# A change to a kernel

A Trainium2 kernel in Tile for eight cores. Each change is traced through the code before it is run; then its result is given, and at the end why.

## The inputs

From the reference program:

~~~python
kernel_name = 'mk_seq_postln_d1_jaxref_r4_5de41b'
~~~

The reference program's inputs, by name, type and shape, before any split over the cores:

~~~text
L0_attn_embedded: bfloat16 [8, 512, 256]
L0_attn_Wq: bfloat16 [256, 256]
L0_attn_bq: bfloat16 [256]
L0_attn_Wk: bfloat16 [256, 256]
L0_attn_bk: bfloat16 [256]
L0_attn_Wv: bfloat16 [256, 256]
L0_attn_bv: bfloat16 [256]
L0_attn_gamma: bfloat16 [256]
L0_attn_beta: bfloat16 [256]
L0_ffn_w1_w: bfloat16 [1024, 256]
L0_ffn_w1_s: bfloat16 [1024]
L0_ffn_w2_w: bfloat16 [1024, 256]
L0_ffn_w2_s: bfloat16 [1024]
L0_ffn_h1_w: bfloat16 [1024, 1024]
L0_ffn_h1_s: bfloat16 [1024]
L0_ffn_h2_w: bfloat16 [1024, 1024]
L0_ffn_h2_s: bfloat16 [1024]
L0_ffn_w3_w: bfloat16 [256, 1024]
L0_ffn_w3_s: bfloat16 [256]
~~~

## The kernel

This version passes the check below.

~~~python
import concourse.bass as bass
from concourse import mybir
from concourse.masks import make_identity
BF = mybir.dt.bfloat16
F32 = mybir.dt.float32
ACT = mybir.ActivationFunctionType
ALU = mybir.AluOpType
AX = mybir.AxisListType
def input_shard_spec():
    return {"L0_attn_embedded": (("core_a", "core_b", "hbm"), None, None)}
def kernel(tc, ins, outs):
    nc = tc.nc
    out = outs[0]
    x_d = ins["L0_attn_embedded"][0]
    SC = 1.0 / float(512.0 ** 0.5)
    EPS = 1e-5
    from contextlib import ExitStack
    with ExitStack() as es:
        cp = es.enter_context(tc.sbuf_pool(name="consts", bufs=1))
        wp = es.enter_context(tc.sbuf_pool(name="weights", bufs=1))
        ap_ = es.enter_context(tc.sbuf_pool(name="acts", bufs=1))
        pp = es.enter_context(tc.sbuf_pool(name="probs", bufs=4))
        tp = es.enter_context(tc.sbuf_pool(name="tmp", bufs=2))
        ps_s = es.enter_context(tc.psum_pool(name="ps_s", bufs=3))
        ps_t = es.enter_context(tc.psum_pool(name="ps_t", bufs=3))
        ps_a = es.enter_context(tc.psum_pool(name="ps_a", bufs=1))
        ps_m = es.enter_context(tc.psum_pool(name="ps_m", bufs=1))
        ET = mybir.EngineType
        es.enter_context(tc.manual_schedule(engines={ET.PE, ET.Activation, ET.DVE, ET.Pool, ET.SP}))
        wz = cp.tile([128, 512], BF, name="wz")
        nc.vector.memset(wz[:], 0.0)
        def warm(n=1):
            wm = ps_m.tile([128, 256], F32, name="mm")
            for _ in range(n):
                nc.tensor.matmul(wm[:], wz[:, 0:128], wz[:, 0:256], start=True, stop=True)
        warm(18)
        wqP = wp.tile([128, 2, 16, 32], BF, name="wqP")
        wkP = wp.tile([128, 2, 16, 32], BF, name="wkP")
        nc.gpsimd.memset(wqP[:], 0.0)
        nc.vector.memset(wkP[:], 0.0)
        def wload(name, d, rows, cols):
            t = wp.tile([128, cols // 128, rows], BF, name=name)
            nc.sync.dma_start_transpose(out=t[:], in_=d)
            return t
        xT = wload("xT", x_d, 512, 256)
        wqT = wload("wqT", ins["L0_attn_Wq"][:, :], 256, 256)
        wkT = wload("wkT", ins["L0_attn_Wk"][:, :], 256, 256)
        wvT = wload("wvT", ins["L0_attn_Wv"][:, :], 256, 256)
        w1T = wload("w1T", ins["L0_ffn_w1_w"][:, :], 1024, 256)
        w2T = wload("w2T", ins["L0_ffn_w2_w"][:, :], 1024, 256)
        h1T = wload("h1T", ins["L0_ffn_h1_w"][:, :], 1024, 1024)
        h2T = wload("h2T", ins["L0_ffn_h2_w"][:, :], 1024, 1024)
        w3T = wload("w3T", ins["L0_ffn_w3_w"][:, :], 256, 1024)
        brow = cp.tile([1, 2, 16, 32], BF, name="brow")
        nc.vector.memset(brow[:], 0.0)
        nc.vector.memset(brow[:, 1, :, 16:17], 1.0)
        nc.scalar.dma_start(out=brow[:, 0, :, 0:16], in_=ins["L0_attn_bq"][:].rearrange("(o h d) -> o h d", o=1, d=16))
        nc.scalar.dma_start(out=brow[:, 1, :, 0:16], in_=ins["L0_attn_bk"][:].rearrange("(o h d) -> o h d", o=1, d=16))
        bvr = cp.tile([1, 256], BF, name="bvr")
        nc.scalar.dma_start(out=bvr[:], in_=ins["L0_attn_bv"][:].rearrange("(o c) -> o c", o=1))
        or1 = cp.tile([1, 128], BF, name="or1")
        nc.vector.memset(or1[:], 1.0)
        x_sb = ap_.tile([128, 4, 256], BF, name="x_sb")
        nc.gpsimd.dma_start(out=x_sb[:], in_=x_d.rearrange("(t p) c -> p t c", p=128))
        scr = cp.tile([16, 128], BF, name="scr")
        s1r = cp.tile([128, 1024], BF, name="s1r")
        s2r = cp.tile([128, 1024], BF, name="s2r")
        nc.gpsimd.dma_start(out=s1r[:], in_=ins["L0_ffn_w1_s"][:].partition_broadcast(128))
        nc.gpsimd.dma_start(out=s2r[:], in_=ins["L0_ffn_w2_s"][:].partition_broadcast(128))
        for i, n in enumerate(["h1_s", "h2_s"]):
            nc.gpsimd.dma_start(out=scr[8 * i:8 * i + 8, :], in_=ins["L0_ffn_" + n][:].rearrange("(a b) -> a b", b=128))
        gam = cp.tile([128, 256], BF, name="gam")
        bet = cp.tile([128, 256], BF, name="bet")
        w3s = cp.tile([128, 256], BF, name="w3s")
        nc.gpsimd.dma_start(out=gam[:], in_=ins["L0_attn_gamma"][:].partition_broadcast(128))
        nc.gpsimd.dma_start(out=bet[:], in_=ins["L0_attn_beta"][:].partition_broadcast(128))
        nc.gpsimd.dma_start(out=w3s[:], in_=ins["L0_ffn_w3_s"][:].partition_broadcast(128))
        ident = cp.tile([128, 128], BF, name="ident")
        make_identity(nc, ident[:])
        one1 = cp.tile([1, 1], BF, name="one1")
        nc.vector.memset(one1[:], 1.0)
        mps = [cp.tile([128, 4, 32], BF, name="mpad%d" % i) for i in range(4)]
        for m_ in mps:
            nc.vector.memset(m_[:], 0.0)
        vone = cp.tile([128, 32], BF, name="vone")
        nc.vector.memset(vone[:], 0.0)
        nc.vector.memset(vone[:, 16:17], 1.0)
        mhalf = cp.tile([128, 1], F32, name="mhalf")
        nc.vector.memset(mhalf[:], -0.5)
        def padw(P_, T_, eng):
            o, i = P_[:, :, :, 0:16], T_[:].rearrange("p a (h d) -> p a h d", d=16)
            if eng is nc.scalar:
                eng.copy(o, i)
            else:
                eng.tensor_copy(o, i)
        bps = ps_m.tile([128, 8], F32, name="mm")
        for j in range(2):
            for g in range(4):
                nc.tensor.matmul(bps[:, 4 * j + g:4 * j + g + 1],
                                 brow[:, j, 4 * g:4 * g + 4, :].rearrange("p h d -> p (h d)"), one1[:],
                                 start=True, stop=True)
        bcol = cp.tile([128, 8], F32, name="bcol")
        nc.vector.tensor_copy(bcol[:], bps[:])
        scol = cp.tile([128, 16], F32, name="scol")
        def mk_scol():
            sps = ps_m.tile([128, 16], BF, name="mm")
            nc.tensor.transpose(sps[:], scr[:], ident[0:16, 0:16])
            nc.vector.tensor_copy(scol[:], sps[:])
        qT = ap_.tile([128, 4, 512], BF, name="qT")
        kT = ap_.tile([128, 4, 512], BF, name="kT")
        qA = ap_.tile([128, 4, 512], BF, name="qA")
        vF = ap_.tile([128, 4, 16, 32], BF, name="vF")
        vZ = ap_.tile([128, 4, 16, 32], BF, name="vZ")
        nc.gpsimd.memset(vF[:], 0.0)
        nc.gpsimd.memset(vF[:, :, :, 16:17], 1.0)
        nc.gpsimd.memset(vZ[:], 0.0)
        def proj_qk(dst, wP, j, g, pool, nm, eng):
            p = pool.tile([128, 512], F32, name=nm)
            for a in range(2):
                nc.tensor.matmul(p[:], wP[:, a, 4 * g:4 * g + 4, :].rearrange("p h d -> p (h d)"), xT[:, a, :],
                                 start=(a == 0), stop=(a == 1))
            bias = bcol[:, 4 * j + g:4 * j + g + 1]
            if eng is nc.scalar:
                nc.scalar.activation(dst[:, g, :], p[:], ACT.Identity, bias=bias)
            else:
                nc.vector.tensor_scalar(out=dst[:, g, :], in0=p[:], scalar1=bias, scalar2=None, op0=ALU.add)
        def proj_half(dst, wP, j, g, f):
            c = slice(256 * f, 256 * f + 256)
            p = ps_t.tile([128, 256], F32, name="st")
            for a in range(2):
                nc.tensor.matmul(p[:], wP[:, a, 4 * g:4 * g + 4, :].rearrange("p h d -> p (h d)"), xT[:, a, c],
                                 start=(a == 0), stop=(a == 1))
            nc.scalar.activation(dst[:, g, c], p[:], ACT.Identity, bias=bcol[:, 4 * j + g:4 * j + g + 1])
        def proj_v(kt):
            p = ps_t.tile([128, 256], F32, name="st")
            for a in range(2):
                nc.tensor.matmul(p[:], xT[:, a, kt * 128:(kt + 1) * 128], wvT[:, a, :], start=(a == 0), stop=False)
            nc.tensor.matmul(p[:], or1[:], bvr[:], start=False, stop=True)
            nc.scalar.copy(vF[:, kt, :, 0:16], p[:].rearrange("p (h d) -> p h d", d=16))
            nc.gpsimd.tensor_copy(vZ[:, kt, :, 0:16], vF[:, kt, :, 0:16])
        def s_head(u, hh):
            g, qt = divmod(u, 4)
            r = slice(32 * hh, 32 * hh + 32)
            s = ps_s.tile([128, 512], F32, name="s")
            nc.tensor.matmul(s[:], qT[r, g, qt * 128:(qt + 1) * 128], kT[r, g, :], start=True, stop=True)
            nc.vector.tensor_reduce(out=mps[u % 4][:, hh, 16:17], in_=s[:], axis=AX.X, op=ALU.max, negate=True)
        def q_part(u):
            g, qt = divmod(u, 4)
            c = slice(qt * 128, qt * 128 + 128)
            p = ps_m.tile([128, 128], F32, name="mm")
            nc.tensor.matmul(p[:], mps[u % 4][:].rearrange("p h d -> p (h d)"), ident[:], start=True, stop=False)
            nc.tensor.matmul(p[:], ident[:], qT[:, g, c], start=False, stop=True)
            nc.scalar.copy(qA[:, g, c], p[:])
        avs = [None] * 4
        Ps = {}
        def t_head(u, hh):
            g, qt = divmod(u, 4)
            c = slice(qt * 128, qt * 128 + 128)
            if hh == 0:
                Ps[u] = pp.tile([128, 4, 4, 128], BF, name="P")
            r = slice(32 * hh, 32 * hh + 32)
            st = ps_t.tile([128, 4, 128], F32, name="st")
            for kt in range(4):
                nc.tensor.matmul(st[:, kt, :], kT[r, g, kt * 128:(kt + 1) * 128], qA[r, g, c], start=True, stop=True)
            nc.scalar.activation(Ps[u][:, hh], st[:], ACT.Exp, scale=SC)
        Pms = {}
        def mask(u):
            g, qt = divmod(u, 4)
            Pms[u] = pp.tile([128, 4, 128], BF, name="Pm")
            nc.gpsimd.affine_select(out=Pms[u][:], in_=Ps[u][:, :, qt, :], pattern=[[0, 4], [-1, 128]],
                                    compare_op=ALU.is_ge, fill=0.0, base=0, channel_multiplier=1)
        def av_part(u):
            g, qt = divmod(u, 4)
            if qt == 0:
                avs[g] = ps_a.tile([128, 512], F32, name="av")
            av = avs[g]
            c = slice(qt * 128, qt * 128 + 128)
            P, Pm = Ps.pop(u), Pms.pop(u)
            mms = [(kt, "F" if kt > qt else "1", False) for kt in range(4)] + [(qt, "Z", True)]
            for n, (kt, w, masked) in enumerate(mms):
                for hh in range(4):
                    r = slice(32 * hh, 32 * hh + 32)
                    W = vone[:] if w == "1" else (vF if w == "F" else vZ)[:, kt, 4 * g + hh, :]
                    nc.tensor.matmul(av[r, c], W, Pm[:, hh, :] if masked else P[:, hh, kt, :],
                                     start=(n == 0), stop=(n == 4), skip_group_check=True)
        x1 = ap_.tile([128, 4, 256], BF, name="x1")
        x1T = ap_.tile([128, 2, 512], BF, name="x1T")
        xb = ap_.tile([128, 4, 256], F32, name="xb")
        def stats(src):
            st6 = tp.tile([128, 6], F32, name="st6")
            mv = tp.tile([128, 2], F32, name="mv")
            rs = tp.tile([128, 1], F32, name="rs")
            nc.vector.bn_stats(st6[:], src)
            nc.vector.bn_aggr(mv[:], st6[:])
            nc.vector.tensor_scalar(out=rs[:], in0=mv[:, 1:2], scalar1=EPS, scalar2=None, op0=ALU.add)
            nc.gpsimd.tensor_tensor(out=rs[:], in0=rs[:], in1=mhalf[:], op=ALU.pow)
            return mv, rs
        def z_steps(g):
            fast = g in (1, 3)
            T = {}
            def tr():
                T["zt"] = tp.tile([128, 16, 32], F32, name="zt")
                nc.vector.transpose(out=T["zt"][:], in_=avs[g][:].rearrange("p (t j) -> p j t", j=16))
            def rec():
                T["rd"] = tp.tile([128, 16, 1], F32, name="rd")
                nc.vector.reciprocal(T["rd"][:], T["zt"][:, :, 16:17])
            eng = nc.vector if fast else nc.gpsimd
            def mul():
                T["y"] = tp.tile([128, 16, 16], F32, name="y")
                eng.tensor_tensor(out=T["y"][:], in0=T["zt"][:, :, 0:16], in1=T["rd"][:].to_broadcast([128, 16, 16]), op=ALU.mult)
                T["yf"] = T["y"][:].rearrange("p j d -> p (j d)")
            def add():
                eng.tensor_tensor(out=T["yf"], in0=T["yf"], in1=x_sb[:, g, :], op=ALU.add)
            def mkstats(key, nm):
                def bn():
                    T["st6"] = tp.tile([128, 6], F32, name="st6")
                    nc.vector.bn_stats(T["st6"][:], T[key])
                def agg():
                    T["mv"] = tp.tile([128, 2], F32, name="mv")
                    nc.vector.bn_aggr(T["mv"][:], T["st6"][:])
                def rs():
                    T["rs"] = tp.tile([128, 1], F32, name="rs")
                    nc.vector.tensor_scalar(out=T["rs"][:], in0=T["mv"][:, 1:2], scalar1=EPS, scalar2=None, op0=ALU.add)
                    nc.gpsimd.tensor_tensor(out=T["rs"][:], in0=T["rs"][:], in1=mhalf[:], op=ALU.pow)
                def nmr():
                    T["nm"] = tp.tile([128, 1], F32, name="nm")
                    nc.vector.scalar_tensor_tensor(out=T["nm"][:], in0=T["mv"][:, 0:1], scalar=-1.0, in1=T["rs"][:],
                                                   op0=ALU.mult, op1=ALU.mult)
                return [bn, agg, rs] + ([nmr] if nm else [])
            def yn():
                T["yn"] = tp.tile([128, 256], F32, name="yn")
                T["ynf"] = T["yn"][:]
            def n1f():
                yn()
                nc.vector.scalar_tensor_tensor(out=T["ynf"], in0=T["yf"], scalar=T["mv"][:, 0:1], in1=gam[:],
                                               op0=ALU.subtract, op1=ALU.mult)
            def n2f():
                nc.vector.scalar_tensor_tensor(out=T["ynf"], in0=T["ynf"], scalar=T["rs"][:], in1=xb[:, g, :],
                                               op0=ALU.mult, op1=ALU.add)
            def n3f():
                nc.vector.tensor_scalar(out=x1[:, g, :], in0=T["ynf"], scalar1=T["mv"][:, 0:1], scalar2=T["rs"][:],
                                        op0=ALU.subtract, op1=ALU.mult)
            def n1s():
                yn()
                nc.scalar.activation(T["ynf"], T["yf"], ACT.Identity, bias=T["nm"][:], scale=T["rs"][:])
            def n2s():
                nc.gpsimd.tensor_tensor(out=T["ynf"], in0=T["ynf"], in1=gam[:], op=ALU.mult)
                nc.gpsimd.tensor_tensor(out=T["ynf"], in0=T["ynf"], in1=xb[:, g, :], op=ALU.add)
            def n3s():
                nc.scalar.activation(x1[:, g, :], T["ynf"], ACT.Identity, bias=T["nm"][:], scale=T["rs"][:])
            def pt():
                T["p"] = ps_m.tile([128, 2, 128], BF, name="mm")
                for a in range(2):
                    nc.tensor.transpose(T["p"][:, a, :], x1[:, g, a * 128:(a + 1) * 128], ident[:])
            def cp_():
                nc.scalar.copy(x1T[:, :, g * 128:(g + 1) * 128], T["p"][:])
            def nop():
                pass
            N = [nop]
            if fast:
                return ([tr, rec, mul, add] + mkstats("yf", False) + N + [n1f, n2f] + mkstats("ynf", False) + N * 2
                        + [n3f] + N * 3 + [pt, cp_])
            return ([tr, rec, mul, add] + N * 3 + mkstats("yf", True)[:3] + N + mkstats("yf", True)[3:] + N + [n1s, n2s] + N * 4
                    + mkstats("ynf", True)[:3] + N + mkstats("ynf", True)[3:] + N + [n3s] + N * 4 + [pt, cp_])
        hA = ap_.tile([128, 8, 512], BF, name="hA")
        hB = ap_.tile([128, 8, 512], BF, name="hB")
        mine = ap_.tile([128, 4, 256], BF, name="mine")
        w1S = wp.tile([128, 2, 1024], BF, name="w1S")
        w2S = wp.tile([128, 2, 1024], BF, name="w2S")
        def l1(tk, ots, pool, nm):
            w = tk.stop - tk.start
            n = len(ots)
            T = {}
            def mm():
                T["ab"] = pool.tile([128, 2, n, w], F32, name=nm)
                for j, W in enumerate((w1S, w2S)):
                    for i, ot in enumerate(ots):
                        for a in range(2):
                            nc.tensor.matmul(T["ab"][:, j, i, :], W[:, a, ot * 128:ot * 128 + 128], x1T[:, a, tk],
                                             start=(a == 0), stop=(a == 1))
            def act():
                T["t"] = tp.tile([128, n, w], F32, name="si", bufs=3)
                nc.scalar.activation(T["t"][:], T["ab"][:, 0], ACT.Tanh, scale=0.5)
                T["b"] = tp.tile([128, n, w], BF, name="sb", bufs=3)
                nc.scalar.activation(T["b"][:], T["ab"][:, 1], ACT.Copy, scale=0.5)
            def dve():
                T["u"] = tp.tile([128, n, w], BF, name="su", bufs=3)
                nc.vector.scalar_tensor_tensor(out=T["u"][:], in0=T["t"][:], scalar=1.0, in1=T["ab"][:, 0],
                                               op0=ALU.add, op1=ALU.mult)
            def pool_():
                nc.gpsimd.tensor_tensor(out=hA[:, ots[0]:ots[0] + n, tk], in0=T["u"][:], in1=T["b"][:], op=ALU.mult)
            return [mm, act, dve, pool_]
        def hid(f, src, W, dst, so, o2):
            tk = slice(f * 256, f * 256 + 256)
            p = ps_t.tile([128, 2, 256], F32, name="st")
            for i in range(2):
                ot = 2 * o2 + i
                for k in range(8):
                    nc.tensor.matmul(p[:, i, :], W[:, k, ot * 128:ot * 128 + 128], src[:, k, tk], start=(k == 0), stop=(k == 7))
            for i in range(2):
                ot = 2 * o2 + i
                nc.scalar.activation(dst[:, ot, tk], p[:, i, :], ACT.Gelu, scale=scol[:, so + ot:so + ot + 1])
        w3S = wp.tile([128, 8, 256], BF, name="w3S")
        def w3_mm(o, g, ks):
            if ks[0] == 0:
                nc.tensor.matmul(o[:], ident[:], x1[:, g, :], start=True, stop=False)
            for k in ks:
                nc.tensor.matmul(o[:], hA[:, k, g * 128:g * 128 + 128], w3S[:, k, :], start=False, stop=(k == 7))
        def w3_fin(os_, gs):
            st6 = [tp.tile([128, 6], F32, name="st6") for _ in gs]
            mv = [tp.tile([128, 2], F32, name="mv") for _ in gs]
            rs = [tp.tile([128, 1], F32, name="rs") for _ in gs]
            R = range(len(gs))
            for i in R:
                nc.vector.bn_stats(st6[i][:], os_[i][:])
            for i in R:
                nc.vector.bn_aggr(mv[i][:], st6[i][:])
            for i in R:
                nc.vector.tensor_scalar(out=rs[i][:], in0=mv[i][:, 1:2], scalar1=EPS, scalar2=None, op0=ALU.add)
            for i in R:
                nc.gpsimd.tensor_tensor(out=rs[i][:], in0=rs[i][:], in1=mhalf[:], op=ALU.pow)
            for i in R:
                nc.vector.tensor_scalar(out=mine[:, gs[i], :], in0=os_[i][:], scalar1=mv[i][:, 0:1], scalar2=rs[i][:],
                                        op0=ALU.subtract, op1=ALU.mult)
        every = ap_.tile([128, 8, 4, 256], BF, name="every")
        def send(g0, n):
            dst = every[:, :, g0:g0 + n, :]
            with tc.collective(replica_groups=[list(range(8))], shared_outs=[dst], sems=1) as cc:
                (recv,) = cc.sems
                cc.remote_dma_broadcast_einops(dst.rearrange("p r t c -> p r (t c)"),
                                               mine[:, g0:g0 + n, :].rearrange("p t c -> p (t c)"),
                                               remote_sem=recv, repeat="R p f -> S p R f")
                cc.wait_inc(recv, 16, acquire=[dst])
            for g in range(g0, g0 + n):
                nc.sync.dma_start(out=out[:, 128 * g:128 * g + 128, :].rearrange("r p c -> p r c"), in_=every[:, :, g, :])
        padw(wqP, wqT, nc.vector)
        padw(wkP, wkT, nc.scalar)
        proj_qk(qT, wqP, 0, 0, ps_s, "s", nc.scalar)
        proj_qk(kT, wkP, 1, 0, ps_t, "st", nc.vector)
        for hh in range(4):
            s_head(0, hh)
        proj_v(0)
        for hh in range(4):
            s_head(1, hh)
            if hh == 1:
                q_part(0)
                proj_v(1)
        s_head(2, 0)
        s_head(2, 1)
        later = [[] for _ in range(64 + 40)]
        for i, kt in ((0, 2), (2, 3)):
            later[i].append(lambda kt=kt: proj_v(kt))
        for i, g, d in ((1, 1, 1), (10, 2, 3), (24, 3, 3)):
            for n in range(4):
                dst, wP, j, f = (kT, wkP, 1, n) if n < 2 else (qT, wqP, 0, n - 2)
                later[i + d * n].append(lambda dst=dst, wP=wP, j=j, g=g, f=f: proj_half(dst, wP, j, g, f))
        later[22].append(mk_scol)
        for q in range(16):
            j, a, hf = q // 8, (q // 4) % 2, q % 4
            later[2 + 2 * q].append(lambda j=j, a=a, c=slice(256 * hf, 256 * hf + 256): nc.gpsimd.tensor_tensor(
                out=(w1S, w2S)[j][:, a, c], in0=(w1T, w2T)[j][:, a, c], in1=(s1r, s2r)[j][:, c], op=ALU.mult))
        for g in range(4):
            later[12 * g].append(lambda g=g: nc.gpsimd.tensor_tensor(
                out=xb[:, g, :], in0=x_sb[:, g, :], in1=bet[:], op=ALU.add))
        def fold3(k):
            nc.gpsimd.tensor_tensor(out=w3S[:, k, :], in0=w3T[:, k, :], in1=w3s[:], op=ALU.mult)
        zend = []
        for g in range(4):
            base = 4 * (4 * g + 5) + 1
            st = z_steps(g)
            if (base + len(st) - 2) % 4 == 3:
                st.insert(-2, lambda: None)
            for i, f in enumerate(st):
                later[base + i].append(f)
            zend.append(base + i)
        for g in range(2):
            for p in range(4):
                for i, f in enumerate(l1(slice(128 * g, 128 * g + 128), [2 * p, 2 * p + 1], ps_t, "st")):
                    later[zend[g] + 4 + 3 * p + i].append(f)
        assert len(later) > max(zend)
        for u in range(18):
            for h in range(4):
                si_ = 4 * u + h + 10
                if si_ < 64:
                    s_head(si_ // 4, si_ % 4)
                if u < 16:
                    t_head(u, h)
                if h == 0 and u + 1 < 16:
                    q_part(u + 1)
                if h == 0 and u > 1:
                    av_part(u - 2)
                if h == 3 and u < 16:
                    mask(u)
                for f in later[4 * u + h]:
                    f()
        last = zend[1] + 4 + 9 + 3 + 1
        for l in later[72:last]:
            for f in l:
                f()
        fl = [f for l in later[max(last, 72):] for f in l]
        def nxt(n):
            for _ in range(n):
                if fl:
                    fl.pop(0)()
        def l1b(o2):
            A, B = [l1(slice(256, 512), [2 * o2 + i], ps_s, "s") for i in range(2)]
            for a, b in zip(A, B):
                a()
                b()
        for o2 in range(4):
            hid(0, hA, h1T, hB, 0, o2)
            nxt(5 if o2 < 3 else 99)
        for k in range(8):
            fold3(k)
        l1b(0)
        for o2 in range(4):
            hid(0, hB, h2T, hA, 8, o2)
            if o2 < 3:
                l1b(o2 + 1)
        hid(1, hA, h1T, hB, 0, 0)
        oA = [ps_s.tile([128, 256], F32, name="s") for _ in range(2)]
        for t in range(2):
            w3_mm(oA[t], t, range(8))
        w3_fin(oA, [0, 1])
        send(0, 2)
        for o2 in range(1, 4):
            hid(1, hA, h1T, hB, 0, o2)
        for o2 in range(4):
            hid(1, hB, h2T, hA, 8, o2)
        oB = [ps_s.tile([128, 256], F32, name="s") for _ in range(2)]
        for t in range(2):
            w3_mm(oB[t], 2 + t, range(6))
        for t in range(2):
            w3_mm(oB[t], 2 + t, range(6, 8))
        w3_fin(oB, [2, 3])
        send(2, 1)
        send(3, 1)
~~~

## The check

Each version is built for the chip and then run in the instruction-level simulator with its race detector on. The run must end, and the outputs must be finite and agree with the reference within bounds. A version can fail by a data race, a semaphore race, a deadlock, NaN or inf, wrong values, a read of memory that it has not written, or a refusal by the build. The simulator fills memory that was never written with NaN and refuses most reads of bytes that still belong to an earlier tile. Tile gives a tile its slot at its first write; tiles of one tag take their slots in the order in which the code first writes them, while other ready work may be reordered; a deadlock over slots is found when the kernel is built.

## Change 1, to the kernel above

~~~diff
--- before.py
+++ after.py
@@ -61,20 +61,12 @@
         or1 = cp.tile([1, 128], BF, name="or1")
         nc.vector.memset(or1[:], 1.0)
         x_sb = ap_.tile([128, 4, 256], BF, name="x_sb")
-        nc.gpsimd.dma_start(out=x_sb[:], in_=x_d.rearrange("(t p) c -> p t c", p=128))
         scr = cp.tile([16, 128], BF, name="scr")
         s1r = cp.tile([128, 1024], BF, name="s1r")
         s2r = cp.tile([128, 1024], BF, name="s2r")
-        nc.gpsimd.dma_start(out=s1r[:], in_=ins["L0_ffn_w1_s"][:].partition_broadcast(128))
-        nc.gpsimd.dma_start(out=s2r[:], in_=ins["L0_ffn_w2_s"][:].partition_broadcast(128))
-        for i, n in enumerate(["h1_s", "h2_s"]):
-            nc.gpsimd.dma_start(out=scr[8 * i:8 * i + 8, :], in_=ins["L0_ffn_" + n][:].rearrange("(a b) -> a b", b=128))
         gam = cp.tile([128, 256], BF, name="gam")
         bet = cp.tile([128, 256], BF, name="bet")
         w3s = cp.tile([128, 256], BF, name="w3s")
-        nc.gpsimd.dma_start(out=gam[:], in_=ins["L0_attn_gamma"][:].partition_broadcast(128))
-        nc.gpsimd.dma_start(out=bet[:], in_=ins["L0_attn_beta"][:].partition_broadcast(128))
-        nc.gpsimd.dma_start(out=w3s[:], in_=ins["L0_ffn_w3_s"][:].partition_broadcast(128))
         ident = cp.tile([128, 128], BF, name="ident")
         make_identity(nc, ident[:])
         one1 = cp.tile([1, 1], BF, name="one1")
@@ -114,6 +106,14 @@
         nc.gpsimd.memset(vF[:], 0.0)
         nc.gpsimd.memset(vF[:, :, :, 16:17], 1.0)
         nc.gpsimd.memset(vZ[:], 0.0)
+        nc.gpsimd.dma_start(out=x_sb[:], in_=x_d.rearrange("(t p) c -> p t c", p=128))
+        nc.gpsimd.dma_start(out=s1r[:], in_=ins["L0_ffn_w1_s"][:].partition_broadcast(128))
+        nc.gpsimd.dma_start(out=s2r[:], in_=ins["L0_ffn_w2_s"][:].partition_broadcast(128))
+        for i, n in enumerate(["h1_s", "h2_s"]):
+            nc.gpsimd.dma_start(out=scr[8 * i:8 * i + 8, :], in_=ins["L0_ffn_" + n][:].rearrange("(a b) -> a b", b=128))
+        nc.gpsimd.dma_start(out=gam[:], in_=ins["L0_attn_gamma"][:].partition_broadcast(128))
+        nc.gpsimd.dma_start(out=bet[:], in_=ins["L0_attn_beta"][:].partition_broadcast(128))
+        nc.gpsimd.dma_start(out=w3s[:], in_=ins["L0_ffn_w3_s"][:].partition_broadcast(128))
         def proj_qk(dst, wP, j, g, pool, nm, eng):
             p = pool.tile([128, 512], F32, name=nm)
             for a in range(2):
@@ -163,6 +163,29 @@
             for kt in range(4):
                 nc.tensor.matmul(st[:, kt, :], kT[r, g, kt * 128:(kt + 1) * 128], qA[r, g, c], start=True, stop=True)
             nc.scalar.activation(Ps[u][:, hh], st[:], ACT.Exp, scale=SC)
+        def quad(si, u, hs):
+            tiles = []
+            for i in si:
+                uu, hh = divmod(i, 4)
+                g, qt = divmod(uu, 4)
+                r = slice(32 * hh, 32 * hh + 32)
+                s_ = ps_s.tile([128, 512], F32, name="s")
+                nc.tensor.matmul(s_[:], qT[r, g, qt * 128:(qt + 1) * 128], kT[r, g, :], start=True, stop=True)
+                tiles.append((uu, hh, s_))
+            if hs:
+                g, qt = divmod(u, 4)
+                c = slice(qt * 128, qt * 128 + 128)
+                if hs[0] == 0:
+                    Ps[u] = pp.tile([128, 4, 4, 128], BF, name="P")
+                sts = [ps_t.tile([128, 4, 128], F32, name="st") for _ in hs]
+                for kt in range(4):
+                    for hh, st in zip(hs, sts):
+                        r = slice(32 * hh, 32 * hh + 32)
+                        nc.tensor.matmul(st[:, kt, :], kT[r, g, kt * 128:(kt + 1) * 128], qA[r, g, c], start=True, stop=True)
+                for hh, st in zip(hs, sts):
+                    nc.scalar.activation(Ps[u][:, hh], st[:], ACT.Exp, scale=SC)
+            for uu, hh, s_ in tiles:
+                nc.vector.tensor_reduce(out=mps[uu % 4][:, hh, 16:17], in_=s_[:], axis=AX.X, op=ALU.max, negate=True)
         Pms = {}
         def mask(u):
             g, qt = divmod(u, 4)
@@ -357,7 +380,7 @@
         later[22].append(mk_scol)
         for q in range(16):
             j, a, hf = q // 8, (q // 4) % 2, q % 4
-            later[2 + 2 * q].append(lambda j=j, a=a, c=slice(256 * hf, 256 * hf + 256): nc.gpsimd.tensor_tensor(
+            later[8 + 2 * q].append(lambda j=j, a=a, c=slice(256 * hf, 256 * hf + 256): nc.gpsimd.tensor_tensor(
                 out=(w1S, w2S)[j][:, a, c], in0=(w1T, w2T)[j][:, a, c], in1=(s1r, s2r)[j][:, c], op=ALU.mult))
         for g in range(4):
             later[12 * g].append(lambda g=g: nc.gpsimd.tensor_tensor(
@@ -366,7 +389,7 @@
             nc.gpsimd.tensor_tensor(out=w3S[:, k, :], in0=w3T[:, k, :], in1=w3s[:], op=ALU.mult)
         zend = []
         for g in range(4):
-            base = 4 * (4 * g + 5) + 1
+            base = 4 * (4 * g + 5)
             st = z_steps(g)
             if (base + len(st) - 2) % 4 == 3:
                 st.insert(-2, lambda: None)
@@ -375,25 +398,22 @@
             zend.append(base + i)
         for g in range(2):
             for p in range(4):
-                for i, f in enumerate(l1(slice(128 * g, 128 * g + 128), [2 * p, 2 * p + 1], ps_t, "st")):
-                    later[zend[g] + 4 + 3 * p + i].append(f)
+                for i, f in enumerate(l1(slice(128 * g, 128 * g + 128), [2 * p, 2 * p + 1], ps_s, "s")):
+                    later[max(54, zend[g] + 4) + 2 * p + i].append(f)
         assert len(later) > max(zend)
         for u in range(18):
-            for h in range(4):
-                si_ = 4 * u + h + 10
-                if si_ < 64:
-                    s_head(si_ // 4, si_ % 4)
-                if u < 16:
-                    t_head(u, h)
-                if h == 0 and u + 1 < 16:
+            for d in range(2):
+                i0 = 4 * u + 2 * d + 10
+                quad([i for i in (i0, i0 + 1) if i < 64], u, [2 * d, 2 * d + 1] if u < 16 else [])
+                if d == 0 and u + 1 < 16:
                     q_part(u + 1)
-                if h == 0 and u > 1:
-                    av_part(u - 2)
-                if h == 3 and u < 16:
+                if d == 1 and u < 16:
                     mask(u)
-                for f in later[4 * u + h]:
+                if d == 1 and 1 <= u <= 16:
+                    av_part(u - 1)
+                for f in later[4 * u + 2 * d] + later[4 * u + 2 * d + 1]:
                     f()
-        last = zend[1] + 4 + 9 + 3 + 1
+        last = zend[1] + 4 + 6 + 3 + 1
         for l in later[72:last]:
             for f in l:
                 f()
~~~

### Trace

**Step 1. The hunks.**
- Hunk 1 removes eight Pool-queue loads (`x_sb`, `s1r`, `s2r`, two into `scr`, `gam`, `bet`, `w3s`).
- Hunk 2 puts the same eight after the `vF` and `vZ` memsets.
- Hunk 3 adds `quad`: up to two "s" tiles in `ps_s`, two "st" tiles in `ps_t`, a "P" tile, and writes to `mps`.
- Hunk 4 delays the `w1S`/`w2S` folds from slot `2 + 2 * q` to `8 + 2 * q`.
- Hunk 5 starts `z_steps` one slot earlier.
- Hunk 6 moves early `l1` tiles from `ps_t` to `ps_s` and changes their slots. It also pairs the trips, moves `q_part`, `mask` and `av_part`, and recomputes `last`.

**Step 2. Moved loads: does any reader now precede its writer?** `x_sb` and `bet` are first read by the `xb` lambda in `later[0]`. `s1r` is read by the folds, `scr` by `mk_scol` in `later[22]`, `gam` in `n1f`/`n2s`, and `w3s` in `fold3`. All run after the first call `padw(wqP, wqT, nc.vector)`, which is below the new place. `make_identity` and `bps` read none of them. Destinations and sources are unchanged, and Tile orders the readers on the loads.

**Step 3. `quad` coverage.** The prologue issues score heads 0..7 plus `s_head(2, 0)` and `s_head(2, 1)`, so 0..9. The first trip has i0=10 and issues 10, 11; then 12, 13. At u=6, d=0, i0=34. At u=13, d=0, i0=62 gives 62, 63; at d=1, i0=64 is filtered out. Every head is issued once. `hs` is [0,1] and [2,3] for u<16, and `Ps[u]` is created when `hs[0] == 0`. At u=16, 17 both lists are empty and the body does nothing.

**Step 4. PSUM in `quad`: can two row tiles meet in one bank?** The Trainium skill's PSUM page says that two TensorE writes from different row tiles of one tiling mode into one bank × quadrant collide. The inner loop alternates heads: `for hh, st in zip(hs, sts)` writes row tile 0 then row tile 32, but to different `st` tiles. Each is 4·128·4 = 2048 bytes, a whole bank. The "s" tiles are 512·4 = 2048 bytes, also whole banks. One `st` receives a single row group. A reused slot is written only after its exp or reduce has released it. `start=True` clears bits across the bank, but each `st[:, kt, :]` is a single matmul, so nothing later accumulates there. The bank total is still 3+3+1+1 = 8.

**Step 5. Can `quad` wait for a slot that its own later code frees?** It opens two "s" tiles out of three and two "st" out of three; the activations and reduces follow in the same call. Earlier tiles were consumed in earlier code. `proj_half` and `proj_v` take one "st" and read it at once. No first write waits on a reader that stands later in the code.

**Step 6. `q_part` and `mps`.** At trip u, d=0, heads to 4u+11 are reduced, and `q_part(u + 1)` needs 4u+4..4u+7. For u=0 that is 4..7, from the prologue. Overwriting: `quad` at u, d=1 writes unit u+3, hence `mps[(u-1)%4]`, last read by `q_part(u-1)` in trip u-2. `qA` for unit u is written in trip u-1, before both halves of `quad` read it.

**Step 7. Projections against the paired issue.** For g=1 the slots are 1, 2 (kT) and 3, 4 (qT). Unit 4, head 16, issues at u=1, d=1; slot 4 runs at u=1, d=0, before it. For g=2 the slots are 10, 13, 16, 19, and head 32 issues at slot 22. For g=3 they are 24, 27, 30, 33, and head 48 issues at slot 38. `proj_v(2)` and `proj_v(3)` run in slots 0 and 2. `av_part(0)` runs at u=1, d=1, now earlier than before yet still after both.

**Step 8. `av_part` and the single `av` bank.** `av_part(u - 1)` runs for u=1..16, units 0..15, after `mask(u-1)` in the preceding trip. Group 0 ends with unit 3 at u=4, d=1. `tr` for g=0 is at slot base=20, u=5, d=0. Unit 4 opens the next "av" at u=5, d=1, after `tr` in the code. For g=3, unit 15 runs at u=16, d=1, and `tr` is at slot 68, u=17, d=0. The one-slot pool therefore turns over cleanly, and the earlier base matches the earlier `av_part`.

**Step 9. The "mm" tag, one slot.** Would a `q_part` fall between `pt` and `cp_`? That would stall PE on a copy queued behind `q_part`'s own copy on ScalarE. The slow list has 32 entries. For g=0 base+30=50, 50%4=2, no insert: `pt` 50 and `cp_` 51 run adjacently in one half. For g=1, the fast list has 21 entries; 36+19=55, 55%4=3, so one step is inserted: `pt` 56, `cp_` 57, both in u=14, d=0, after `q_part(15)`. For g=2 they are 82, 83; for g=3, 88, 89, with no `q_part` left. `mk_scol` opens and empties its tile in one call.

**Step 10. Two-deep temporaries.** g=0 opens its second `mv` at slot 40 and uses it to 43; g=1 opens its first at 41 and second at 47. For `rs`: g=0 opens at 41, used by `n3s` at 45; g=1 at 42, used to 45, and again at 48. The third opening always follows the release of the first. `st6` at slot 40: g=0's `agg` is appended before g=1's `bn`. g=2/g=3 repeat this 32 slots later. `yn` for g=2 opens at 65, after g=0's last use at 45.

**Step 11. `l1` in `ps_s`.** zend[0]=51, so L=max(54, 55)=55; zend[1]=57, so L=61. The last score tile issues at slot 52 and is reduced there, so no "s" from `quad` interleaves. g=0: mm at 55, 57, 59, 61 and dve at 57, 59, 61, 63. Slot 61 holds g=0 p2's dve, then p3's mm and g=1 p0's mm: two live tiles of three. Slot 63 runs both dve steps and then the next mm. "si", "sb" and "su" hold at most three in the same order; slot 62 runs p2's `pool_` before two `act` steps. The tile is 2·2·128·4 = 2048 bytes, so it fits. `x1T` is ready at 51 and 57.

**Step 12. Folds and the tail.** The last fold is at 8+30=38, before 55. g=1's last `pool_` is at 67+3=70, inside the loop's last pair 70, 71. `last`=57+4+6+3+1=71, so `later[72:71]` is empty, and `fl` starts at max(71, 72)=72: no slot is dropped or run twice. Slots up to 89 lie below 104. `hid(0, hA, ...)` comes after every early `l1`; `nxt(99)` empties `fl` before `l1b(0)` reads tokens 256..511 of `x1T`.

**Step 13. Weighing.** No fault was found; arithmetic per element is unchanged. The riskiest new access is `l1` in the three "s" slots; it is closed by `max(54, zend[g] + 4)` together with `if i < 64`, which end score tiles at slot 52. Next is "mm", closed by the `% 4 == 3` insert. The forecast is a pass.

Verdict before the run: it passes the check (chance of passing: 90 in 100).

### Result

The version passed the check.

## Why change 1 passed

A near version deadlocked:

~~~text
concourse.bass_interp.DeadlockException: Deadlock detected!
Tile st_1431 (needed by I-1433, InstMatmult from kernel.py::184) is waiting for a slot of tag 'st' (without tag= or offset=, a tile's tag is its name) of pool 'ps_t' (bufs=3); all of that tag's slots are held by st_1412, st_1421, st_1430.
If the tiles on a line above must be live at the same time, raise bufs= for their tag or give some of them another tag.
Core 0, ins I-1434, InstMatmult from kernel.py::184 deadlocked waiting for instruction I-1433, InstMatmult from kernel.py::184 to start in instruction I-1434
[cut]
~~~

From that version to this one:

~~~diff
--- before.py
+++ after.py
@@ -399,6 +399,6 @@
         for g in range(2):
             for p in range(4):
-                for i, f in enumerate(l1(slice(128 * g, 128 * g + 128), [2 * p, 2 * p + 1], ps_t, "st")):
-                    later[zend[g] + 4 + 3 * p + i].append(f)
+                for i, f in enumerate(l1(slice(128 * g, 128 * g + 128), [2 * p, 2 * p + 1], ps_s, "s")):
+                    later[max(54, zend[g] + 4) + 2 * p + i].append(f)
         assert len(later) > max(zend)
         for u in range(18):
@@ -414,5 +414,5 @@
                 for f in later[4 * u + 2 * d] + later[4 * u + 2 * d + 1]:
                     f()
-        last = zend[1] + 4 + 9 + 3 + 1
+        last = zend[1] + 4 + 6 + 3 + 1
         for l in later[72:last]:
             for f in l:
~~~

The place most easily broken is the slot count once `quad` opens two "st" tiles together, in a pool of three, while `l1` tiles are open. An `l1` tile stays live until `dve`, two slots after `mm`.

The near version put `l1` in `ps_t`, at `zend[g] + 4 + 3 * p + i`. With zend 51 and 57, slot 61 runs `mm` for group 0, p=2 and for group 1, p=0; both `dve` steps stand at slot 63. Between them, `quad` at u=15, d=1 opens two more: four tiles for three slots. The message fits: its line 184 is, by the line numbers of the diff, the "st" matmul in `quad`, so st_1430 and st_1431 are the `quad` pair. The only other "st" tiles open at that call are the two `l1` tiles, so st_1412 and st_1421 are those. PE waits for the slot; on ScalarE the exps precede the `Tanh` that `dve` needs, and the exps wait for PE.

This version takes `ps_s, "s"`. The last score heads, 62 and 63, open and are reduced in `quad` at slot 52; `l1` starts at 55. At `2 * p` spacing each `dve` is appended before the next `mm` of its group, so at most two "s" tiles are live. The rule is from the code and the message: tiles live together must fit their tag's slots.

The trace in hindsight. Steps 5 and 11 decided it: `quad` needs two "st" of three, and `l1` uses "s" only after the scores end. Recounting gives the same values: zend 51 and 57, group 0 `mm` at 55, 57, 59, 61, group 1 at 61, 63, 65, 67, last `pool_` at 70, `pt` at 50, 56, 82, 88. Step 13 credits `max(54, zend[g] + 4)`; the 54 never binds, since 55 and 61 exceed it. The trace did not work out what leaving `l1` in "st" would do; the near version's message supplies that. The pass settles the "mm" and `av` turnover for the build and simulator; a run on a chip is not run.

To carry over. When a change makes one call open several tiles of a tag at once, add every other tile of that tag still live at that call, including those whose last reader is queued some slots later, and compare the sum with `bufs`.
